# A change to a kernel

A Trainium2 kernel in raw Bass for eight cores. Each change is traced through the code before it is run; then its result is given, and at the end why.

## The inputs

From the reference program:

~~~python
kernel_name = 'mk_prb_d1_jaxref_1024_aeea22'
def setup_inputs(seed: int = 0):
    np.random.seed(seed)
    _w = jnp.asarray
    def _L0_attn_setup():
        import jax, jax.numpy as jnp
        import numpy as np
        NUM_HEADS = 16
        ENCODER_DIM = 1024
        HEAD_DIM = ENCODER_DIM // NUM_HEADS
        BATCH, SEQ_LEN = (2, 2048)
        def alibi_slopes(num_heads):
            x = (2.0 ** 8) ** (1.0 / num_heads)
            return jnp.asarray([1.0 / x ** (i + 1) for i in range(num_heads)], dtype=jnp.float32)
        key = jax.random.key(seed)
        ks = jax.random.split(key, 9)
        d = ENCODER_DIM
        s = 0.02
        return {'inputs': jax.random.normal(ks[0], (BATCH, SEQ_LEN, d), dtype=jnp.float32), 'Wq': jax.random.normal(ks[1], (d, d), dtype=jnp.float32) * s, 'bq': jax.random.normal(ks[2], (d,), dtype=jnp.float32) * s, 'Wk': jax.random.normal(ks[3], (d, d), dtype=jnp.float32) * s, 'bk': jax.random.normal(ks[4], (d,), dtype=jnp.float32) * s, 'Wv': jax.random.normal(ks[5], (d, d), dtype=jnp.float32) * s, 'bv': jax.random.normal(ks[6], (d,), dtype=jnp.float32) * s, 'Wo': jax.random.normal(ks[7], (d, d), dtype=jnp.float32) * s, 'bo': jax.random.normal(ks[8], (d,), dtype=jnp.float32) * s}
    _L0_attn_in = _L0_attn_setup()
    def _L0_ffn_setup():
        import jax, jax.numpy as jnp
        import numpy as np
        D_IN, D_HID = (1024, 4096)
        def _ternary(key, shape):
            return jax.random.randint(key, shape, -1, 2).astype(jnp.float32)
        def _tlin(x, w, s):
            return jnp.einsum('bsi,oi->bso', x, w) * s
        key = jax.random.key(seed)
        ks = jax.random.split(key, 12)
        inv = lambda fan: 1.0 / np.sqrt(fan).astype(np.float32)
        return {'x': jax.random.normal(ks[0], (4, 2048, D_IN), dtype=jnp.float32), 'w1_w': _ternary(ks[1], (D_HID, D_IN)), 'w1_s': jax.random.uniform(ks[2], (D_HID,), dtype=jnp.float32) * inv(D_IN), 'w2_w': _ternary(ks[3], (D_HID, D_IN)), 'w2_s': jax.random.uniform(ks[4], (D_HID,), dtype=jnp.float32) * inv(D_IN), 'h1_w': _ternary(ks[5], (D_HID, D_HID)), 'h1_s': jax.random.uniform(ks[6], (D_HID,), dtype=jnp.float32) * inv(D_HID), 'h2_w': _ternary(ks[7], (D_HID, D_HID)), 'h2_s': jax.random.uniform(ks[8], (D_HID,), dtype=jnp.float32) * inv(D_HID), 'w3_w': _ternary(ks[9], (D_IN, D_HID)), 'w3_s': jax.random.uniform(ks[10], (D_IN,), dtype=jnp.float32) * inv(D_HID)}
    _L0_ffn_in = _L0_ffn_setup()
    _d = {
        "L0_attn_inputs": _L0_attn_in["inputs"],
        "L0_attn_Wq": _L0_attn_in["Wq"],
        "L0_attn_bq": _L0_attn_in["bq"],
        "L0_attn_Wk": _L0_attn_in["Wk"],
        "L0_attn_bk": _L0_attn_in["bk"],
        "L0_attn_Wv": _L0_attn_in["Wv"],
        "L0_attn_bv": _L0_attn_in["bv"],
        "L0_attn_Wo": _L0_attn_in["Wo"],
        "L0_attn_bo": _L0_attn_in["bo"],
        "L0_ffn_w1_w": _L0_ffn_in["w1_w"],
        "L0_ffn_w1_s": _L0_ffn_in["w1_s"],
        "L0_ffn_w2_w": _L0_ffn_in["w2_w"],
        "L0_ffn_w2_s": _L0_ffn_in["w2_s"],
        "L0_ffn_h1_w": _L0_ffn_in["h1_w"],
        "L0_ffn_h1_s": _L0_ffn_in["h1_s"],
        "L0_ffn_h2_w": _L0_ffn_in["h2_w"],
        "L0_ffn_h2_s": _L0_ffn_in["h2_s"],
        "L0_ffn_w3_w": _L0_ffn_in["w3_w"],
        "L0_ffn_w3_s": _L0_ffn_in["w3_s"],
    }
    _x0 = _d["L0_attn_inputs"]
    _d["L0_attn_inputs"] = jax.random.normal(jax.random.fold_in(jax.random.key(seed), 1), (4, 4096, 1024), dtype=_x0.dtype)
    del _x0
    return _d
~~~

## The kernel

This version passes the check below. Parts that the changes do not touch are left out, as marked.

~~~python
import math
from contextlib import ExitStack
import numpy as np
import concourse.bass as bass
import concourse.mybir as mybir
from concourse.bass_utils import run_bass_kernel_spmd
F32 = mybir.dt.float32
BF16 = mybir.dt.bfloat16
AF = mybir.ActivationFunctionType
ALU = mybir.AluOpType
B, S, E, H, D = 4, 4096, 1024, 16, 64
DH, QC, NKT = 4096, 2048, 32
THRESH = 64.0
EPS = 1e-5
_xb = (2.0 ** 8) ** (1.0 / H)
SLOPES32 = [float(np.float32(1.0 / _xb ** (i + 1))) for i in range(H)]
def _kt0(h):
    lo = 3968.0 - THRESH / SLOPES32[h]
    return 0 if lo <= 0 else min(NKT - 1, int(math.ceil(lo / 128.0)))
KT0 = [_kt0(h) for h in range(H)]
NP = H // 2
PK0 = [min(KT0[2 * P], KT0[2 * P + 1]) for P in range(NP)]
P0 = [min(P for P in range(NP) if PK0[P] <= kt) for kt in range(NKT)]
KOFF = [sum(NKT - PK0[p] for p in range(P)) * 128 for P in range(NP)]
NPT = sum(NKT - k for k in PK0)
VOFF = [sum(NP - P0[k] for k in range(kt)) * 132 for kt in range(NKT)]
PAIR_ORDER = [7, 0, 6, 1, 5, 2, 4, 3]
BASE = 16512
XN_AT, XIN_AT, V_AT, K_AT, Q_AT, TAB_AT = 0, 65536, 81376, 116224, 150016, 182784
DYN_AT = TAB_AT + 3840
TOK = [(0, 342), (1024, 1366), (684, 1708)]
HN = [342, 342, 340]
A_SZ = 16 * 342 * 2
RAW_AT, T_AT, G_AT, X_AT = 76608, 92992, 125824, 169600
SLOT_OF = [i % 7 if i < 14 else (i - 14) % 3 for i in range(NKT)]
SLOT_NEXT = [next((j for j in range(i + 1, NKT) if SLOT_OF[j] == SLOT_OF[i]), None) for i in range(NKT)]
SLOT_USE = [sum(SLOT_OF[j] == SLOT_OF[i] for j in range(i + 1)) for i in range(NKT)]
def v_units(kt, hf):
    pa = max(P0[kt], 4 * hf)
    return [("V", kt, pa, 4 * hf + 4)] if pa < 4 * hf + 4 else []
def k_units(c, hf):
    return [("K", P, c, 0) for P in range(4 * hf + 3, 4 * hf - 1, -1) if PK0[P] < 4 * c + 4]
def tile_units(kt):
    u = v_units(kt, 1) + v_units(kt, 0)
    return u + k_units(kt // 4, 1) + k_units(kt // 4, 0) if kt % 4 == 0 else u
AFTER = [[] for _ in range(NKT)]
# ... lines 47 to 53 left out
UNITS = [u for a in AFTER for u in a]
UNIT0 = [sum(len(a) for a in AFTER[:i]) for i in range(NKT)]
NU = len(UNITS)
V_DONE = {kt: max(n for n, u in enumerate(UNITS) if u[0] == "V" and u[1] == kt) + 1 for kt in range(NKT)}
BATCHES = [[(qc, P, k) for k in range(kt, min(kt + 2, NKT))]
           for qc in range(4) for P in PAIR_ORDER for kt in range(PK0[P], NKT, 2)]
NB = len(BATCHES)
def sides(P, kt):
    return [s for s in (0, 1) if kt >= KT0[2 * P + s]]
# ... lines 63 to 68 left out
NS = _n
GROUP = {(qc, P): qc * NP + k for qc in range(4) for k, P in enumerate(PAIR_ORDER)}
G_END = {GROUP[qc, P]: N0[qc, P, NKT - 1] + len(sides(P, NKT - 1)) for qc in range(4) for P in range(NP)}
G_OF = {GROUP[k]: k for k in GROUP}
G_BATCH = {GROUP[qc, P]: b + 1 for b, evs in enumerate(BATCHES) for qc, P, kt in evs if kt == NKT - 1}
G_DONE = {b: g for g, b in G_BATCH.items()}
EXPS, PAIR_OF, M_OF, M_TR = [], {}, {}, {}
# ... lines 76 to 92 left out
NM = _m
def filler_order():
    fill, ffn = [], [(k, u) for u in range(128) for k in ("w1", "w2")]
    urgent, todo = [], 0
    for b in range(NB):
        if b - 4 in G_DONE and G_DONE[b - 4] % NP == NP - 1:
            urgent += [("wo", G_DONE[b - 4] // NP * 8 + fo) for fo in range(8)]
        if urgent:
            fill.append(urgent.pop(0))
        else:
            fill.append(ffn[todo])
            todo += 1
    return fill + ffn[todo:] + [("wo", 24 + fo) for fo in range(8)]
FILL = filler_order()
NF = len(FILL)
FIDX = {t: f for f, t in enumerate(FILL)}
F_BANKS = [[6, 7][f % 2] if f < NB else [6, 7, 0, 1, 2, 3][(f - NB) % 6] for f in range(NF)]
F_LAST = {bk: max(f for f in range(NF) if F_BANKS[f] == bk) for bk in (0, 1, 2, 3, 6, 7)}
F_PREV = [max([g for g in range(f) if F_BANKS[g] == F_BANKS[f]], default=None) for f in range(NF)]
def store_pieces(tc):
    got = []
    for p in range(3):
        for t in range(2):
            a, b = max(tc * 512, TOK[p][t]), min(tc * 512 + 512, TOK[p][t] + HN[p])
            if a < b:
                got.append((p, t, a, b))
    return got
def u_of(u):
    return u // 2, 2 * (u // 64) + u % 2
HO_CNT = [sum(len(store_pieces(u_of(v)[1])) for v in range(u % 3, u + 1, 3)) for u in range(128)]
HO_END = [[HO_CNT[max(v for v in range(64 * T + 64) if v % 3 == k)] for k in range(3)] for T in range(2)]
def ac_of(w):
    return w % 2 if w < 24 else w - 24
AC_CNT = [sum(ac_of(v) == ac_of(w) for v in range(w + 1)) for w in range(32)]
LAYERS = [(p, y, j) for p in range(3) for y, m in ((0, 16), (1, 16), (2, 4)) for j in range(m)]
NJ = len(LAYERS)
JOF = {k: J for J, k in enumerate(LAYERS)}
HCNT = [sum(LAYERS[i][1] < 2 for i in range(J)) for J in range(NJ)]
OPS = ["h11", "h21", "h22", "t1", "t2", "t3", "t4"]
PRODUCTS = ["h11", "h21", "t4", "t2", "t3", "t1", "h22"]
C11, U2, U3, C21, U4, C22, C12 = range(7)
FREES = [None, C11, C21, U2, U3, C22, C12]
RESULTS = [("c11", C11, 0, 0), ("c21", C21, 1, 0), ("c22", C22, 1, 1), ("c12", C12, 0, 1)]
def build_nc():
    nc = bass.Bass("TRN2", target_bir_lowering=False)
    es = ExitStack()
    xk = nc.dram_tensor("xk", [NKT, 128, E], F32, kind="ExternalInput").ap()
    xT = nc.dram_tensor("xT", [8, 128, QC], F32, kind="ExternalInput").ap()
    WD = {n: nc.dram_tensor(n, [E, E], F32, kind="ExternalInput").ap() for n in ("Wq", "Wk", "Wv", "Wo")}
    cvec = nc.dram_tensor("cvec", [128, 200], F32, kind="ExternalInput").ap()
    w12 = nc.dram_tensor("w12", [32, 128, 2, 8, 128], F32, kind="ExternalInput").ap()
    h1sl = nc.dram_tensor("h1sl", [32, 128, 32, 128], F32, kind="ExternalInput").ap()
    h2sl = nc.dram_tensor("h2sl", [32, 128, 32, 128], F32, kind="ExternalInput").ap()
    w3sl = nc.dram_tensor("w3sl", [8, 128, 32, 128], F32, kind="ExternalInput").ap()
    out = nc.dram_tensor("out", [8, 128, QC], F32, kind="ExternalOutput").ap()
    h_d = nc.dram_tensor("h_d", [3, 2, 128, 32, 342], BF16, kind="Internal").ap()
    w3_d = nc.dram_tensor("w3_d", [8, 128, 32, 128], BF16, kind="Internal").ap()
    nc.alloc_sbuf_tensor("arena", [128, 106368], BF16)
    def sb(name, shape, dt, at):
        return nc.alloc_sbuf_tensor_at(name, shape, dt, offset=BASE + at).ap()
    XN = sb("XN", [128, 2, 2, 8, 1024], BF16, XN_AT)
    V = sb("V", [128, NPT * 132], BF16, V_AT)
    K = sb("K", [128, NPT * 128], BF16, K_AT)
    Q = sb("Q", [128, 4, 8, 512], BF16, Q_AT)
    Wk = sb("Wk", [128, 8, 1024], BF16, Q_AT)
    Wv = sb("Wv", [128, 8, 1024], BF16, Q_AT + 16384)
    cv = sb("cv", [128, 200], F32, TAB_AT)
    p2 = sb("p2", [128, 512], F32, TAB_AT + 800)
    ws = sb("ws", [128, 64], F32, TAB_AT + 2848)
    idb = sb("idb", [128, 128], BF16, TAB_AT + 3104)
    st = sb("st", [128, 4, 16], F32, TAB_AT + 3360)
    eps = sb("eps", [128, 1], F32, TAB_AT + 3616)
    xin = [sb(f"xin{i}", [128, 1024], F32, DYN_AT + 4096 * i if i < 3 else XIN_AT + 2048 + 4096 * (i - 3))
           for i in range(7)]
    xnb = [sb(f"xnb{i}", [128, 1024], BF16, DYN_AT + 12288 + 2048 * i if i < 2 else XIN_AT) for i in range(3)]
    idf = sb("idf", [128, 128], F32, DYN_AT + 24576)
    XV = [sb(f"XV{i}", [128, 8, 128], BF16, DYN_AT + 16384 + 2048 * i) for i in range(4)]
    Wq = sb("Wq", [128, 8, 1024], BF16, 49152)
    eT = [sb(f"eT{i}", [128, 1024], BF16, DYN_AT + 2048 * i if i < 3 else 47104) for i in range(4)]
    C = [sb(f"C{i}", [128, 4, 2, 64], BF16, DYN_AT + 6144 + 1024 * i) for i in range(2)]
    RC = sb("RC", [128, 2, 2, 4], F32, DYN_AT + 8192)
    DN = sb("DN", [128, 2, 2, 4], F32, DYN_AT + 8256)
    TH = [sb(f"TH{i}", [128, 512], F32, DYN_AT + 14336 + 2048 * i) for i in range(2)]
    HO = [sb(f"HO{i}", [128, 512], BF16, DYN_AT + 18432 + 1024 * i) for i in range(3)]
    AC = [sb(f"AC{i}", [128, 512], F32, DYN_AT + 21504 + 2048 * i if i < 2 else 32768 + 2048 * (i - 2))
          for i in range(8)]
    W12 = [sb(f"W12{i}", [128, 2, 8, 128], BF16, 32768 + 4096 * i) for i in range(3)]
    Wo = sb("Wo", [128, 8, 1024], BF16, 49152)
    SETS = [{k: sb("B" + k, [128, 16, 342], BF16, at) for k, at in (
        ("t2", T_AT), ("t4", T_AT + A_SZ), ("t3", T_AT + 2 * A_SZ), ("h11", G_AT), ("h21", G_AT + A_SZ),
        ("h22", G_AT + 2 * A_SZ), ("t1", G_AT + 3 * A_SZ))},
        {k: sb("A" + k, [128, 16, 342], BF16, A_SZ * i) for i, k in enumerate(OPS)}]
    QW = {k: [sb(f"W{k}{i}", [128, 16, 128], BF16, at) for i, at in enumerate(two)] for k, two in (
        ("11", (RAW_AT, DYN_AT + 9632)), ("12", (RAW_AT + 4096, DYN_AT + 13728)),
        ("21", (RAW_AT + 8192, DYN_AT + 17824)), ("22", (RAW_AT + 12288, X_AT + 8192)))}
    X1 = sb("X1", [128, 16, 128], BF16, X_AT)
    X2 = sb("X2", [128, 16, 128], BF16, X_AT + 4096)
    R = {k: sb("R" + k, [128, 342], F32, DYN_AT + 1376 * i)
         for i, k in enumerate(("p1", "u2", "u3", "c11", "c12", "c21", "c22"))}
    TF = [sb(f"TF{i}", [128, 342], F32, TAB_AT + 800 + 1376 * i) for i in range(2)]
    PS2 = [nc.alloc_psum_tensor(f"PS{i}", [128, 1024], F32).ap() for i in range(4)]
    BK = [PS2[i // 2][:, (i % 2) * 512:(i % 2 + 1) * 512] for i in range(8)]
    def sem(n):
        return es.enter_context(nc.semaphore(n))
    l_cv = sem("l_cv")
    l_x = [sem(f"l_x{i}") for i in range(7)]
    l_wv = [sem(f"l_wv{i}") for i in range(2)]
    l_wk = [sem(f"l_wk{i}") for i in range(2)]
    l_wq, l_wo = sem("l_wq"), sem("l_wo")
    l_w12 = [sem(f"l_w12{i}") for i in range(3)]
    l_ho = [sem(f"l_ho{i}") for i in range(3)]
    l_ac = [sem(f"l_ac{i}") for i in range(8)]
    l_g = [sem(f"l_g{i}") for i in range(8)]
    l_cp = sem("l_cp")
    l_w3 = [sem(f"l_w3{i}") for i in range(8)]
    l_q = {k: [sem(f"l_q{k}{i}") for i in range(2)] for k in QW}
    l_o = [sem(f"l_o{i}") for i in range(4)]
    s_idf, s_sel, s_idb = sem("s_idf"), sem("s_sel"), sem("s_idb")
    s_bn, s_ag, s_sd, s_rc, s_ap = sem("s_bn"), sem("s_ag"), sem("s_sd"), sem("s_rc"), sem("s_ap")
    s_tr, s_ev, s_xv, s_u, s_ue = sem("s_tr"), sem("s_ev"), sem("s_xv"), sem("s_u"), sem("s_ue")
    s_p2, s_F, s_tab, s_ones, s_hi, s_den = (sem(k) for k in ("s_p2", "s_F", "s_tab", "s_ones", "s_hi", "s_den"))
    s_q, s_qa, s_qd = sem("s_q"), sem("s_qa"), sem("s_qd")
    s_qk, s_exp, s_av, s_ca, s_cb = sem("s_qk"), sem("s_exp"), sem("s_av"), sem("s_ca"), sem("s_cb")
    s_dn, s_rd, s_tp = sem("s_dn"), sem("s_rd"), sem("s_tp")
    s_f, s_th, s_tm, s_fd = sem("s_f"), sem("s_th"), sem("s_tm"), sem("s_fd")
    s_gs, s_pr, s_sm, s_p1, s_cm = sem("s_gs"), sem("s_pr"), sem("s_sm"), sem("s_p1"), sem("s_cm")
    s_ac, s_df, s_ct = sem("s_ac"), sem("s_df"), sem("s_ct")
    F = p2.rearrange("p (h k) -> p h k", k=NKT)
    def v_at(kt, P):
        return VOFF[kt] + (P - P0[kt]) * 132
    def side_bank(s):
        return BK[4 + s][:, 0:264].rearrange("p (b c) -> p b c", c=66)
    def tile_at(n):
        return BK[M_OF[n] % 2 * 2 + PAIR_OF[n][1]]
    def exp_at(n):
        x, i = PAIR_OF[n]
        return eT[x % 4][:, 512 * i:512 * i + 512]
    def own(d, qc):
        return XN[:, 0, qc // 2, d, (qc % 2) * 512:(qc % 2 + 1) * 512]
    def xn_at(kt):
        c0 = (kt % 16) * 64
        return XN[:, :, kt // 16, :, c0:c0 + 64]
    def unit_bank(n):
        return 3 + n % 5
    def q_evict_count(m, par):
        return sum(PAIR_ORDER[v % 8] % 2 == par for v in range(m + 1))
    Q_LAST = {unit_bank(NU + m): m for m in range(27, 32)}
    def operands(p, y):
        return SETS[(p + y) % 2]
    def arrived(e, k, J):
        e.wait_ge(l_q[k][J % 2], 16 * (J // 2 + 1))
    def tensor_program(e):
# ... lines 245 to 275 left out
        def q_evicted(m):
            if PAIR_ORDER[m % 8] % 2 == 0:
                e.wait_ge(s_qa, q_evict_count(m, 0))
            else:
                e.wait_ge(s_qd, q_evict_count(m, 1))
# ... lines 281 to 314 left out
        def scores(qc, P, kt):
# ... lines 316 to 323 left out
            for k, s in enumerate(sides(P, kt)):
                e.matmul(tile_at(n + k), K[64 * s:64 * s + 64, ko:ko + 128],
                         Q[64 * s:64 * s + 64, qc, P, :], start=True, stop=True,
                         tile_position=(64 * s, 0)).then_inc(s_qk, 1)
        def values(qc, P, kt):
            n, g = N0[qc, P, kt], GROUP[qc, P]
            for k, s in enumerate(sides(P, kt)):
                first = kt == KT0[2 * P + s]
                e.wait_ge(s_exp, M_OF[n + k] + 1)
                if first and g:
                    e.wait_ge((s_ca, s_cb)[s], g)
                elif first:
                    q_evicted(Q_LAST[4 + s])
                vo = v_at(kt, P) + 66 * s
                for qb in range(4):
                    t = e.matmul(side_bank(s)[:, qb, :], exp_at(n + k)[:, 128 * qb:128 * qb + 128], V[:, vo:vo + 66],
                                 start=(first and qb == 0), stop=(kt == NKT - 1), skip_group_check=True)
                t.then_inc(s_av, 1)
        def transposed(g):
            e.wait_ge(s_exp, M_TR[g] - 1)
            e.wait_ge(s_cb, g + 1)
            bank = BK[M_TR[g] % 2 * 2].bitcast(BF16)
            for qb in range(4):
                t = e.transpose(bank[:, 128 * qb:128 * qb + 128], C[g % 2][:, qb, :, :].rearrange("p s r -> p (s r)"), idb[:, :])
            t.then_inc(s_tp, 1)
        e.wait_ge(s_den, 32)
        e.wait_ge(s_ue, NU)
        for b in range(NB + 1):
# ... lines 352 to 360 left out
            if len(prev) == 2:
                values(*prev[1])
            if b - 1 in G_DONE:
                transposed(G_DONE[b - 1])
# ... lines 365 to 372 left out
        for J, (p, y, j) in enumerate(LAYERS):
            n, ops = HN[p], operands(p, y)
            W = [QW[k][J % 2] for k in ("11", "12", "22")] + [X2, QW["21"][J % 2], X1, QW["12"][J % 2]]
            for r in range(7):
                q = 7 * J + r
                bank = BK[q % 8]
                if q < 8:
                    if q in F_LAST:
# ... lines 381 to 387 left out
                if r < 3:
                    arrived(e, ("11", "12", "22")[r], J)
                else:
                    e.wait_ge(s_sm, 8 * J + (4, 6, 2, 8)[r - 3])
                if j == 0 and y == 0:
                    if r < 2:
                        e.wait_ge(l_g[2 + 4 * r], 16 * (p + 1))
                        e.wait_ge(l_g[3 + 4 * r], 16 * (p + 1))
                    else:
                        e.wait_ge(s_gs, 16 * p + (12, 8, 4, 16, 0)[r - 2])
                elif j == 0 and r in (0, 1, 3, 4, 6):
                    e.wait_ge(s_ct, 5 * HCNT[J] - {0: 4, 1: 3, 3: 0, 4: 1, 6: 2}[r])
                elif j == 0:
                    e.wait_ge(s_df, 4 * HCNT[J] - {2: 0, 5: 2}[r])
                for c in range(16):
                    m = e.matmul(bank[:, 0:n], W[r][:, c, :], ops[PRODUCTS[r]][:, c, 0:n], start=(c == 0), stop=(c == 15))
                m.then_inc(s_pr, 1)
    def scalar_program(e):
        def deviation(i):
            s = st[:, i % 4, :]
            e.wait_ge(s_ag, i + 1)
            e.activation(s[:, 14:15], s[:, 13:14], AF.Sqrt, bias=eps[:, 0:1], scale=1.0).then_inc(s_sd, 1)
        e.wait_ge(l_cv, 16)
        for i in range(3):
            deviation(i)
        for i in range(NKT):
# ... lines 414 to 418 left out
            if i == 1:
                e.wait_ge(s_p2, 16)
                e.activation(p2[:, :], p2[:, :], AF.Exp, bias=0.0, scale=1.0).then_inc(s_F, 1)
            if i == 2:
                e.wait_ge(s_F, 1)
            for n, (kind, a, b, c) in enumerate(AFTER[i], UNIT0[i]):
                bank = BK[unit_bank(n)]
                e.wait_ge(s_u, n + 1)
                if kind == "V":
# ... lines 428 to 433 left out
                else:
# ... lines 435 to 437 left out
                    e.activation(K[:, ko:ko + w].rearrange("p (t h r) -> p h t r", h=2, r=64),
                                 bank[:, 0:w].rearrange("p (h t r) -> p h t r", h=2, r=64), AF.Identity,
                                 bias=cv[:, P:P + 1], scale=1.0).then_inc(s_ue, 1)
        e.wait_ge(s_u, NU)
        for m in range(32):
            qc, P = m // 8, PAIR_ORDER[m % 8]
            if P % 2 == 0:
                e.wait_ge(s_q, m + 1)
                e.activation(Q[:, qc, P, :], BK[unit_bank(NU + m)], AF.Identity, bias=cv[:, 8 + P:9 + P],
                             scale=1.0).then_inc(s_qa, 1)
        def gate(f):
            kind, k = FILL[f]
            if kind == "w1":
                j, tc = u_of(k)
                e.wait_ge(s_f, f + 1)
                if k >= 2:
                    e.wait_ge(s_fd, FIDX["w2", k - 2] + 1)
                e.activation(TH[k % 2][:, :], BK[F_BANKS[f]], AF.Tanh, bias=0.0,
                             scale=ws[:, j % 32:j % 32 + 1]).then_inc(s_th, 1)
        e.wait_ge(s_q, 32)
        e.wait_ge(s_tab, 1)
        def context(g):
            qc, P = G_OF[g]
            e.wait_ge(s_tp, g + 1)
            e.activation(Q[:, qc, P, :], BK[M_TR[g] % 2 * 2].bitcast(BF16)[:, 0:512], AF.Identity,
                         bias=cv[:, 144 + P:145 + P], scale=1.0).then_inc(s_exp, 1)
        for b in range(NB + 1):
            if b < NB:
                for n, k in EXPS[b]:
                    e.wait_ge(s_qk, n + k)
                    e.activation(eT[PAIR_OF[n][0] % 4][:, 0:512 * k], PS2[M_OF[n] % 2][:, 0:512 * k], AF.Exp,
                                 bias=0.0, scale=0.125).then_inc(s_exp, 1)
            if b - 1 in G_DONE:
                context(G_DONE[b - 1])
# ... lines 472 to 478 left out
        def result(J, r):
            p, y, j = LAYERS[J]
            name, of, hf, t = RESULTS[r]
            n, R_ = HN[p], R[RESULTS[r][0]]
            e.wait_ge(s_cm, 7 * J + of + 1)
            if y < 2:
                c0 = (80, 112)[y] + j + 16 * hf
                e.activation(R_[:, 0:n], R_[:, 0:n], AF.Gelu, bias=0.0, scale=cv[:, c0:c0 + 1]).then_inc(s_ac, 1)
            else:
                c0 = 160 + j + 4 * hf
                e.activation(R_[:, 0:n], R_[:, 0:n], AF.Identity, bias=0.0, scale=cv[:, c0:c0 + 1]).then_inc(s_ac, 1)
        for J, (p, y, j) in enumerate(LAYERS):
            n, into = HN[p], operands(p, y + 1)
            e.wait_ge(s_pr, 7 * J + 1)
            if J:
                e.wait_ge(s_cm, 7 * (J - 1) + U2 + 1)
            else:
                e.wait_ge(s_av, NS)
            e.copy(R["p1"][:, 0:n], BK[7 * J % 8][:, 0:n]).then_inc(s_p1, 1)
            for r in range(4):
                result(J, r)
                if y < 2 and r < 3:
                    e.wait_ge(s_ac, 4 * J + r + 1)
                    e.copy(into[("h11", "h21", "h22")[r]][:, j, 0:n], R[RESULTS[r][0]][:, 0:n]).then_inc(s_ct, 1)
            if y < 2:
                e.wait_ge(s_df, 4 * HCNT[J] + 1)
                e.copy(into["t3"][:, j, 0:n], TF[0][:, 0:n]).then_inc(s_ct, 1)
                e.wait_ge(s_df, 4 * HCNT[J] + 3)
                e.copy(into["t2"][:, j, 0:n], TF[1][:, 0:n]).then_inc(s_ct, 1)
    def vector_program(e):
        def statistics(i):
            s, x = st[:, i % 4, :], xin[SLOT_OF[i]]
            e.wait_ge(l_x[SLOT_OF[i]], 16 * SLOT_USE[i])
            if i >= 4:
                e.wait_ge(s_ap, i - 3)
            e.bn_stats(s[:, 0:6], x[:, 0:512])
            e.bn_stats(s[:, 6:12], x[:, 512:1024]).then_inc(s_bn, 1)
            e.wait_ge(s_bn, i + 1)
            e.bn_aggr(s[:, 12:14], s[:, 0:12]).then_inc(s_ag, 1)
        def normalise(i):
            s = st[:, i % 4, :]
            e.wait_ge(s_sd, i + 1)
            e.reciprocal(s[:, 15:16], s[:, 14:15]).then_inc(s_rc, 1)
            e.wait_ge(s_rc, i + 1)
            if i >= 3:
                e.wait_ge(s_tr, i - 2)
            e.tensor_scalar(xnb[i % 3][:, :], xin[SLOT_OF[i]][:, :], s[:, 12:13], s[:, 15:16],
                            ALU.subtract, ALU.mult).then_inc(s_ap, 1)
# ... lines 527 to 532 left out
        for i in range(NKT):
# ... lines 534 to 537 left out
            if i == 1:
                e.wait_ge(l_cv, 16)
                for h in range(H):
                    e.tensor_scalar(p2[:, h * 32:(h + 1) * 32], cv[:, 168:200], -4095.0, SLOPES32[h],
                                    ALU.add, ALU.mult).then_inc(s_p2, 1)
                e.tensor_scalar(ws[:, 0:32], cv[:, 16:48], 0.5, None, ALU.mult).then_inc(s_ones, 1)
                e.wait_ge(s_ones, 1)
                e.tensor_tensor(ws[:, 32:64], ws[:, 0:32], cv[:, 48:80], ALU.mult).then_inc(s_tab, 1)
        e.wait_ge(s_F, 1)
        e.wait_ge(s_tr, NKT)
# ... lines 548 to 555 left out
        for m in range(32):
            qc, P = m // 8, PAIR_ORDER[m % 8]
            if P % 2 == 1:
                e.wait_ge(s_q, m + 1)
                e.tensor_scalar(Q[:, qc, P, :], BK[unit_bank(NU + m)], cv[:, 8 + P:9 + P], None,
                                ALU.add).then_inc(s_qd, 1)
        def normalised(g):
            e.wait_ge(s_av, G_END[g])
            if g >= 2:
                e.wait_ge(s_tp, g - 1)
            for s in range(2):
                e.tensor_reduce(DN[:, g % 2, s, :], side_bank(s)[:, :, 64:66], mybir.AxisListType.X, ALU.add).then_inc(s_dn, 1)
            for s in range(2):
                e.wait_ge(s_dn, 2 * g + s + 1)
# ... lines 570 to 575 left out
        def finish_fill(f):
            kind, k = FILL[f]
            bank = BK[F_BANKS[f]]
            if kind == "w1":
                e.wait_ge(s_th, k + 1)
                e.scalar_tensor_tensor(TH[k % 2][:, :], TH[k % 2][:, :], 1.0, bank, ALU.add, ALU.mult).then_inc(s_fd, 1)
            elif kind == "w2":
                hid = u_of(k)[0] % 32
                e.wait_ge(s_f, f + 1)
                e.wait_ge(s_fd, FIDX["w1", k] + 1)
                if k >= 3:
                    e.wait_ge(l_ho[k % 3], 16 * HO_CNT[k - 3])
                e.scalar_tensor_tensor(HO[k % 3][:, :], bank, ws[:, 32 + hid:33 + hid], TH[k % 2][:, :],
                                       ALU.mult, ALU.mult).then_inc(s_fd, 1)
            else:
                fo, a = k % 8, ac_of(k)
                e.wait_ge(s_f, f + 1)
                if AC_CNT[k] > 1:
                    e.wait_ge(l_ac[a], 16 * (AC_CNT[k] - 1))
                e.tensor_scalar(AC[a][:, :], bank, cv[:, 152 + fo:153 + fo], None, ALU.add).then_inc(s_fd, 1)
        e.wait_ge(s_q, 32)
        for b in range(NB + 1):
# ... lines 598 to 601 left out
        def operand_sums(p, k):
            ops, what, c = operands(p, 0), k // 4, slice(4 * (k % 4), 4 * (k % 4) + 4)
            half = k % 4 // 2
            h11, h21, h22, h12 = [ops[x][:, c, :] for x in ("h11", "h21", "h22", "t1")]
            if what == 0:
                e.wait_ge(l_g[0 + half], 16 * (p + 1))
                e.wait_ge(l_g[4 + half], 16 * (p + 1))
                e.tensor_tensor(ops["t3"][:, c, :], h22, h12, ALU.subtract).then_inc(s_gs, 1)
            elif what == 1:
                e.wait_ge(l_g[2 + half], 16 * (p + 1))
                e.wait_ge(s_gs, 16 * p + k - 3)
                e.tensor_tensor(ops["t2"][:, c, :], ops["t3"][:, c, :], h11, ALU.add).then_inc(s_gs, 1)
            elif what == 2:
                e.wait_ge(l_g[6 + half], 16 * (p + 1))
                e.wait_ge(s_gs, 16 * p + k - 3)
                e.tensor_tensor(ops["t4"][:, c, :], ops["t2"][:, c, :], h21, ALU.subtract).then_inc(s_gs, 1)
            else:
                e.wait_ge(s_gs, 16 * p + k - 11)
                e.tensor_tensor(ops["t1"][:, c, :], h12, h11, ALU.subtract).then_inc(s_gs, 1)
        e.wait_ge(s_av, NS)
        for f in range(NB, NF):
            finish_fill(f)
            operand_sums(0, f - NB)
        def half_sum(J, k, h):
            if J == NJ:
                return
            r = slice(8 * h, 8 * h + 8)
            w11, w12_, w21, w22 = [QW[x][J % 2][:, r, :] for x in ("11", "12", "21", "22")]
            s1, s2 = X1[:, r, :], X2[:, r, :]
            if k == 1:
                if h == 0:
                    arrived(e, "21", J)
                    arrived(e, "22", J)
                    if J:
                        e.wait_ge(s_pr, 7 * (J - 1) + 6)
                    else:
                        e.wait_ge(s_f, NF)
                e.tensor_tensor(s1, w21, w22, ALU.add).then_inc(s_sm, 1)
            elif k == 2:
                if h == 0:
                    arrived(e, "11", J)
                    if J:
                        e.wait_ge(s_pr, 7 * (J - 1) + 4)
                e.wait_ge(s_sm, 8 * J + 1 + h)
                e.tensor_tensor(s2, s1, w11, ALU.subtract).then_inc(s_sm, 1)
            elif k == 3:
                e.tensor_tensor(w21, w11, w21, ALU.subtract).then_inc(s_sm, 1)
            else:
                if h == 0:
                    arrived(e, "12", J)
                    e.wait_ge(s_pr, 7 * J + 2)
                e.wait_ge(s_sm, 8 * J + 3 + h)
                e.tensor_tensor(w12_, w12_, s2, ALU.subtract).then_inc(s_sm, 1)
        def combine(J, dst, a, prod, op):
            n = HN[LAYERS[J][0]]
            bank = BK[(7 * J + prod) % 8]
            e.wait_ge(s_pr, 7 * J + prod + 1)
            e.tensor_tensor(R[dst][:, 0:n], R[a][:, 0:n], bank[:, 0:n], op).then_inc(s_cm, 1)
        def result_used(J, r):
            if LAYERS[J][1] == 2:
                e.wait_ge(l_o[r], 16 * (J + 1 - HCNT[J]))
            elif r < 3:
                e.wait_ge(s_ct, 5 * HCNT[J] + r + 1)
            else:
                e.wait_ge(s_df, 4 * HCNT[J] + 2)
        for k in range(2):
            for h in range(2):
                half_sum(0, k + 1, h)
        for J, (p, y, j) in enumerate(LAYERS):
            n, c, into = HN[p], 7 * J, operands(p, y + 1)
            extra = iter(range(16)) if y == 2 and p < 2 else iter(())
            def some(m):
                for _ in range(m):
                    k = next(extra_all, None)
                    if k is not None:
                        operand_sums(p + 1, k)
            if y == 2 and j == 0:
                extra_all = extra
            elif y < 2:
                extra_all = iter(())
            e.wait_ge(s_p1, J + 1)
            if J:
                result_used(J - 1, 0)
            combine(J, "c11", "p1", 1, ALU.add)
            for k in (3, 4):
                for h in range(2):
                    half_sum(J, k, h)
            if j:
                some(2)
            if J:
                e.wait_ge(s_cm, c - 7 + U4 + 1)
            combine(J, "u2", "p1", 3, ALU.add)
            e.wait_ge(s_cm, c + U2 + 1)
            if J:
                e.wait_ge(s_cm, c - 7 + C22 + 1)
            combine(J, "u3", "u2", 4, ALU.add)
            e.wait_ge(s_cm, c + U3 + 1)
            if J:
                result_used(J - 1, 1)
            combine(J, "c21", "u3", 2, ALU.subtract)
            if j:
                some(2)
            if J:
                result_used(J - 1, 3)
            combine(J, "c12", "u2", 5, ALU.add)
            if J:
                result_used(J - 1, 2)
            combine(J, "c22", "u3", 5, ALU.add)
            half_sum(J + 1, 1, 0)
            half_sum(J + 1, 1, 1)
            e.wait_ge(s_cm, c + U4 + 1)
            combine(J, "c12", "c12", 6, ALU.add)
            half_sum(J + 1, 2, 0)
            if y < 2:
                d = 4 * HCNT[J]
                h11, h12, h21, h22 = [R[x][:, 0:n] for x in ("c11", "c12", "c21", "c22")]
                t3, t2 = TF[0][:, 0:n], TF[1][:, 0:n]
                e.wait_ge(s_ac, 4 * J + 4)
                if d:
                    e.wait_ge(s_ct, 5 * HCNT[J])
                e.tensor_tensor(t3, h22, h12, ALU.subtract).then_inc(s_df, 1)
                e.tensor_tensor(into["t1"][:, j, 0:n], h12, h11, ALU.subtract).then_inc(s_df, 1)
                e.wait_ge(s_df, d + 1)
                e.tensor_tensor(t2, t3, h11, ALU.add).then_inc(s_df, 1)
                e.wait_ge(s_df, d + 3)
                e.tensor_tensor(into["t4"][:, j, 0:n], t2, h21, ALU.subtract).then_inc(s_df, 1)
            half_sum(J + 1, 2, 1)
            if y == 2 and j == 3:
                some(16)
    def gpsimd_program(e):
        e.wait_ge(s_idf, 1)
# ... lines 733 to 735 left out
        e.tensor_copy(idb[:, :], idf[:, :]).then_inc(s_idb, 1)
        def load_kv_weights(hf):
            c = slice(512 * hf, 512 * hf + 512)
            e.dma_start(Wv[:, :, c], WD["Wv"][:, c].rearrange("(d p) j -> p d j", p=128)).then_inc(l_wv[hf], 16)
            e.dma_start(Wk[:, :, c], WD["Wk"][:, c].rearrange("(d p) j -> p d j", p=128)).then_inc(l_wk[hf], 16)
        load_kv_weights(1)
        for i in range(NKT):
# ... lines 743 to 754 left out
        def load_gated(j):
            e.dma_start(W12[j % 3][:, :, :, :], w12[j % 32]).then_inc(l_w12[j % 3], 16)
# ... lines 757 to 761 left out
        def load_quarter(k, J):
            _, y, j = LAYERS[J]
            slab = (h1sl, h2sl, w3_d)[y][j + (int(k[0]) - 1) * (16, 16, 4)[y]]
            if y == 2:
                e.wait_ge(l_w3[j + (int(k[0]) - 1) * 4], 16)
            c = 16 * (int(k[1]) - 1)
            e.dma_start(QW[k][J % 2][:, :, :], slab[:, c:c + 16, :]).then_inc(l_q[k][J % 2], 16)
        def after_fill(f):
            kind, k = FILL[f]
            j = k // 2
            if kind == "w2" and k % 2 == 1:
                e.wait_ge(s_f, f + 1)
                if j + 3 < 64:
                    load_gated(j + 3)
                if j % 8 == 5:
                    e.dma_start(w3_d[j // 8], w3sl[j // 8]).then_inc(l_w3[j // 8], 16)
            elif kind == "wo":
                if k == 0:
                    e.wait_ge(l_cp, 16 * 8)
                e.wait_ge(s_fd, f + 1)
                e.dma_start(out[k % 8][:, k // 8 * 512:k // 8 * 512 + 512], AC[ac_of(k)][:, :],
                            accum_op=ALU.add).then_inc(l_ac[ac_of(k)], 16)
        for b in range(NB + 1):
            if b in G_DONE and G_OF[G_DONE[b]] == (3, 4):
                e.wait_ge(s_av, G_END[G_DONE[b]])
                for k in ("11", "12", "22", "21"):
                    load_quarter(k, 0)
            if b < NB:
                after_fill(b)
        for f in range(NB, NF):
            after_fill(f)
        e.wait_ge(s_f, NF)
        e.wait_ge(s_fd, NF)
        for q in range(3):
            e.wait_ge(l_ho[q], 16 * HO_END[1][q])
        for a in range(8):
            e.wait_ge(l_ac[a], 16 * AC_CNT[24 + a])
        for k in ("11", "12", "22", "21"):
            load_quarter(k, 1)
        def store_result(J, r):
            p, y, j = LAYERS[J]
            if y == 2:
                name, _, hf, t = RESULTS[r]
                e.wait_ge(s_ac, 4 * J + r + 1)
                e.dma_start(out[j + 4 * hf][:, TOK[p][t]:TOK[p][t] + HN[p]], R[name][:, 0:HN[p]],
                            accum_op=ALU.add).then_inc(l_o[r], 16)
        for J in range(NJ):
            if J + 2 < NJ:
                e.wait_ge(s_pr, 7 * J + 1)
                e.wait_ge(s_sm, 8 * J + 6)
                load_quarter("11", J + 2)
            store_result(J, 0)
# ... lines 814 to 824 left out
    def sync_program(e):
        def load_x(i):
            e.dma_start(xin[SLOT_OF[i]][:, :], xk[31 - i]).then_inc(l_x[SLOT_OF[i]], 16)
        e.dma_start(cv[:, :], cvec).then_inc(l_cv, 16)
        for i in range(3):
            load_x(i)
# ... lines 831 to 842 left out
        def after_fill(f):
            kind, k = FILL[f]
            if kind == "w2":
                j, tc = u_of(k)
                e.wait_ge(s_fd, f + 1)
                for p, t, a, b in store_pieces(tc):
                    e.dma_start(h_d[p][t][:, j % 32, a - TOK[p][t]:b - TOK[p][t]],
                                HO[k % 3][:, a - tc * 512:b - tc * 512]).then_inc(l_ho[k % 3], 16)
        def load_gated_values(p):
            ops = operands(p, 0)
            for half in range(2):
                c = slice(8 * half, 8 * half + 8)
                for q, (k, hf, t) in enumerate((("t1", 0, 1), ("h11", 0, 0), ("h22", 1, 1), ("h21", 1, 0))):
                    e.dma_start(ops[k][:, c, 0:HN[p]], h_d[p][t][:, 16 * hf + 8 * half:16 * hf + 8 * half + 8, 0:HN[p]]
                                ).then_inc(l_g[2 * q + half], 16)
        for b in range(NB + 1):
            if b in G_DONE and G_OF[G_DONE[b]] == (3, 5):
                e.wait_ge(s_av, G_END[G_DONE[b]])
                e.wait_ge(s_f, FIDX["wo", 23] + 1)
                for q in range(3):
                    e.wait_ge(l_ho[q], 16 * HO_END[0][q])
                load_gated_values(0)
            if b < NB:
                after_fill(b)
        for f in range(NB, NF):
            after_fill(f)
        for q in range(3):
            e.wait_ge(l_ho[q], 16 * HO_END[1][q])
        for p in range(2):
            e.wait_ge(s_pr, 7 * JOF[p, 2, 0])
            load_gated_values(p + 1)
        e.wait_ge(l_cp, 16 * 8)
        for a in range(8):
            e.wait_ge(l_ac[a], 16 * AC_CNT[24 + a])
        for r in range(4):
            e.wait_ge(l_o[r], 16 * 12)
    with nc.Block() as blk:
        @blk.sync
        def _(e):
            sync_program(e)
        @blk.gpsimd
        def _(e):
            gpsimd_program(e)
        @blk.tensor
        def _(e):
            tensor_program(e)
        @blk.scalar
        def _(e):
            scalar_program(e)
        @blk.vector
        def _(e):
            vector_program(e)
    es.close()
    return nc
def own_rows(par):
    return (np.arange(NKT)[:, None] * 128 + par * 64 + np.arange(64)[None, :]).reshape(-1)
# ... lines 899 to 901 left out
    def col(n, k):
        return np.asarray(ins[n], f32).reshape(k, 128).T
    def slab(w):
        o, i = w.shape
        return np.ascontiguousarray(np.asarray(w, f32).reshape(o // 128, 128, i // 128, 128).transpose(0, 3, 2, 1))
# ... lines 907 to 920 left out
        for at, n, k in ((0, "L0_attn_bk", 8), (8, "L0_attn_bq", 8), (16, "L0_ffn_w1_s", 32),
                         (48, "L0_ffn_w2_s", 32), (80, "L0_ffn_h1_s", 32), (112, "L0_ffn_h2_s", 32),
                         (144, "L0_attn_bv", 8), (152, "L0_attn_bo", 8), (160, "L0_ffn_w3_s", 8)):
# ... lines 924 to 930 left out
def kernel(**inputs):
    in_maps = make_inputs(inputs)
    nc = build_nc()
    res = run_bass_kernel_spmd(nc, in_maps, core_ids=list(range(8)))
    o = np.empty((B, S, E), dtype=np.float32)
    for c in range(8):
        o[c // 2, own_rows(c % 2)] = res.results[c]["out"].reshape(E, QC).T
    return o
~~~

## The check

Each version is built for the chip and then run in the instruction-level simulator with its race detector on. The run must end, and the outputs must be finite and agree with the reference within bounds. A version can fail by a data race, a semaphore race, a deadlock, NaN or inf, wrong values, a read of memory that it has not written, or a refusal by the build. The simulator fills memory that was never written with NaN and refuses most reads of bytes that still belong to an earlier tile.

## Change 1, to the kernel above

~~~diff
--- before.py
+++ after.py
@@ -119,8 +119,9 @@
     return got
 def u_of(u):
     return u // 2, 2 * (u // 64) + u % 2
-HO_CNT = [sum(len(store_pieces(u_of(v)[1])) for v in range(u % 3, u + 1, 3)) for u in range(128)]
-HO_END = [[HO_CNT[max(v for v in range(64 * T + 64) if v % 3 == k)] for k in range(3)] for T in range(2)]
+NHO = 8
+HO_CNT = [sum(len(store_pieces(u_of(v)[1])) for v in range(u % NHO, u + 1, NHO)) for u in range(128)]
+HO_END = [[HO_CNT[max(v for v in range(64 * T + 64) if v % NHO == k)] for k in range(NHO)] for T in range(2)]
 def ac_of(w):
     return w % 2 if w < 24 else w - 24
 AC_CNT = [sum(ac_of(v) == ac_of(w) for v in range(w + 1)) for w in range(32)]
@@ -132,6 +133,12 @@
 PRODUCTS = ["h11", "h21", "t4", "t2", "t3", "t1", "h22"]
 C11, U2, U3, C21, U4, C22, C12 = range(7)
 FREES = [None, C11, C21, U2, U3, C22, C12]
+OB_OF, OB_USE = {}, {}
+for _J, (_p, _y, _j) in enumerate(LAYERS):
+    for _r in range(4 if _y == 2 else 0):
+        OB_OF[_J, _r] = (4 * _j + _r) % 5
+        OB_USE[_J, _r] = sum(i == OB_OF[_J, _r] for i in OB_OF.values()) - 1
+OB_ALL = [sum(i == k for i in OB_OF.values()) for k in range(5)]
 RESULTS = [("c11", C11, 0, 0), ("c21", C21, 1, 0), ("c22", C22, 1, 1), ("c12", C12, 0, 1)]
 def build_nc():
     nc = bass.Bass("TRN2", target_bir_lowering=False)
@@ -173,7 +180,8 @@
     RC = sb("RC", [128, 2, 2, 4], F32, DYN_AT + 8192)
     DN = sb("DN", [128, 2, 2, 4], F32, DYN_AT + 8256)
     TH = [sb(f"TH{i}", [128, 512], F32, DYN_AT + 14336 + 2048 * i) for i in range(2)]
-    HO = [sb(f"HO{i}", [128, 512], BF16, DYN_AT + 18432 + 1024 * i) for i in range(3)]
+    HO = [sb(f"HO{i}", [128, 512], BF16, DYN_AT + (18432 + 1024 * i if i < 3 else 8448 + 1024 * (i - 3)))
+          for i in range(NHO)]
     AC = [sb(f"AC{i}", [128, 512], F32, DYN_AT + 21504 + 2048 * i if i < 2 else 32768 + 2048 * (i - 2))
           for i in range(8)]
     W12 = [sb(f"W12{i}", [128, 2, 8, 128], BF16, 32768 + 4096 * i) for i in range(3)]
@@ -190,6 +198,8 @@
     R = {k: sb("R" + k, [128, 342], F32, DYN_AT + 1376 * i)
          for i, k in enumerate(("p1", "u2", "u3", "c11", "c12", "c21", "c22"))}
     TF = [sb(f"TF{i}", [128, 342], F32, TAB_AT + 800 + 1376 * i) for i in range(2)]
+    OB = [sb(f"OB{i}", [128, 342], F32, at) for i, at in enumerate(
+        (DYN_AT + 21920, TAB_AT + 800, TAB_AT + 2176, DYN_AT + 23296, DYN_AT + 24672))]
     PS2 = [nc.alloc_psum_tensor(f"PS{i}", [128, 1024], F32).ap() for i in range(4)]
     BK = [PS2[i // 2][:, (i % 2) * 512:(i % 2 + 1) * 512] for i in range(8)]
     def sem(n):
@@ -200,13 +210,13 @@
     l_wk = [sem(f"l_wk{i}") for i in range(2)]
     l_wq, l_wo = sem("l_wq"), sem("l_wo")
     l_w12 = [sem(f"l_w12{i}") for i in range(3)]
-    l_ho = [sem(f"l_ho{i}") for i in range(3)]
+    l_ho = [sem(f"l_ho{i}") for i in range(NHO)]
     l_ac = [sem(f"l_ac{i}") for i in range(8)]
     l_g = [sem(f"l_g{i}") for i in range(8)]
     l_cp = sem("l_cp")
     l_w3 = [sem(f"l_w3{i}") for i in range(8)]
     l_q = {k: [sem(f"l_q{k}{i}") for i in range(2)] for k in QW}
-    l_o = [sem(f"l_o{i}") for i in range(4)]
+    l_o = [sem(f"l_o{i}") for i in range(5)]
     s_idf, s_sel, s_idb = sem("s_idf"), sem("s_sel"), sem("s_idb")
     s_bn, s_ag, s_sd, s_rc, s_ap = sem("s_bn"), sem("s_ag"), sem("s_sd"), sem("s_rc"), sem("s_ap")
     s_tr, s_ev, s_xv, s_u, s_ue = sem("s_tr"), sem("s_ev"), sem("s_xv"), sem("s_u"), sem("s_ue")
@@ -391,8 +401,8 @@
                     e.wait_ge(s_sm, 8 * J + (4, 6, 2, 8)[r - 3])
                 if j == 0 and y == 0:
                     if r < 2:
-                        e.wait_ge(l_g[2 + 4 * r], 16 * (p + 1))
-                        e.wait_ge(l_g[3 + 4 * r], 16 * (p + 1))
+                        e.wait_ge(l_g[4 + 2 * r], 16 * (p + 1))
+                        e.wait_ge(l_g[5 + 2 * r], 16 * (p + 1))
                     else:
                         e.wait_ge(s_gs, 16 * p + (12, 8, 4, 16, 0)[r - 2])
                 elif j == 0 and r in (0, 1, 3, 4, 6):
@@ -486,7 +496,11 @@
                 e.activation(R_[:, 0:n], R_[:, 0:n], AF.Gelu, bias=0.0, scale=cv[:, c0:c0 + 1]).then_inc(s_ac, 1)
             else:
                 c0 = 160 + j + 4 * hf
-                e.activation(R_[:, 0:n], R_[:, 0:n], AF.Identity, bias=0.0, scale=cv[:, c0:c0 + 1]).then_inc(s_ac, 1)
+                i = OB_OF[J, r]
+                e.wait_ge(s_df, 4 * HCNT[J])
+                if OB_USE[J, r]:
+                    e.wait_ge(l_o[i], 16 * OB_USE[J, r])
+                e.activation(OB[i][:, 0:n], R_[:, 0:n], AF.Identity, bias=0.0, scale=cv[:, c0:c0 + 1]).then_inc(s_ac, 1)
         for J, (p, y, j) in enumerate(LAYERS):
             n, into = HN[p], operands(p, y + 1)
             e.wait_ge(s_pr, 7 * J + 1)
@@ -583,9 +597,9 @@
                 hid = u_of(k)[0] % 32
                 e.wait_ge(s_f, f + 1)
                 e.wait_ge(s_fd, FIDX["w1", k] + 1)
-                if k >= 3:
-                    e.wait_ge(l_ho[k % 3], 16 * HO_CNT[k - 3])
-                e.scalar_tensor_tensor(HO[k % 3][:, :], bank, ws[:, 32 + hid:33 + hid], TH[k % 2][:, :],
+                if k >= NHO:
+                    e.wait_ge(l_ho[k % NHO], 16 * HO_CNT[k - NHO])
+                e.scalar_tensor_tensor(HO[k % NHO][:, :], bank, ws[:, 32 + hid:33 + hid], TH[k % 2][:, :],
                                        ALU.mult, ALU.mult).then_inc(s_fd, 1)
             else:
                 fo, a = k % 8, ac_of(k)
@@ -605,10 +619,10 @@
             h11, h21, h22, h12 = [ops[x][:, c, :] for x in ("h11", "h21", "h22", "t1")]
             if what == 0:
                 e.wait_ge(l_g[0 + half], 16 * (p + 1))
-                e.wait_ge(l_g[4 + half], 16 * (p + 1))
+                e.wait_ge(l_g[2 + half], 16 * (p + 1))
                 e.tensor_tensor(ops["t3"][:, c, :], h22, h12, ALU.subtract).then_inc(s_gs, 1)
             elif what == 1:
-                e.wait_ge(l_g[2 + half], 16 * (p + 1))
+                e.wait_ge(l_g[4 + half], 16 * (p + 1))
                 e.wait_ge(s_gs, 16 * p + k - 3)
                 e.tensor_tensor(ops["t2"][:, c, :], ops["t3"][:, c, :], h11, ALU.add).then_inc(s_gs, 1)
             elif what == 2:
@@ -659,7 +673,7 @@
             e.tensor_tensor(R[dst][:, 0:n], R[a][:, 0:n], bank[:, 0:n], op).then_inc(s_cm, 1)
         def result_used(J, r):
             if LAYERS[J][1] == 2:
-                e.wait_ge(l_o[r], 16 * (J + 1 - HCNT[J]))
+                e.wait_ge(s_ac, 4 * J + r + 1)
             elif r < 3:
                 e.wait_ge(s_ct, 5 * HCNT[J] + r + 1)
             else:
@@ -686,8 +700,7 @@
             for k in (3, 4):
                 for h in range(2):
                     half_sum(J, k, h)
-            if j:
-                some(2)
+            some((0, 0, 2, 4)[j % 4])
             if J:
                 e.wait_ge(s_cm, c - 7 + U4 + 1)
             combine(J, "u2", "p1", 3, ALU.add)
@@ -699,8 +712,7 @@
             if J:
                 result_used(J - 1, 1)
             combine(J, "c21", "u3", 2, ALU.subtract)
-            if j:
-                some(2)
+            some((0, 0, 2, 4)[j % 4])
             if J:
                 result_used(J - 1, 3)
             combine(J, "c12", "u2", 5, ALU.add)
@@ -719,6 +731,9 @@
                 e.wait_ge(s_ac, 4 * J + 4)
                 if d:
                     e.wait_ge(s_ct, 5 * HCNT[J])
+                if y == 0 and j == 0 and p:
+                    for i in (1, 2):
+                        e.wait_ge(l_o[i], 16 * sum(OB_OF[k] == i for k in OB_OF if k[0] < J))
                 e.tensor_tensor(t3, h22, h12, ALU.subtract).then_inc(s_df, 1)
                 e.tensor_tensor(into["t1"][:, j, 0:n], h12, h11, ALU.subtract).then_inc(s_df, 1)
                 e.wait_ge(s_df, d + 1)
@@ -773,8 +788,8 @@
                 e.wait_ge(s_f, f + 1)
                 if j + 3 < 64:
                     load_gated(j + 3)
-                if j % 8 == 5:
-                    e.dma_start(w3_d[j // 8], w3sl[j // 8]).then_inc(l_w3[j // 8], 16)
+                if j % 6 == 2 and j < 48:
+                    e.dma_start(w3_d[j // 6], w3sl[j // 6]).then_inc(l_w3[j // 6], 16)
             elif kind == "wo":
                 if k == 0:
                     e.wait_ge(l_cp, 16 * 8)
@@ -792,7 +807,7 @@
             after_fill(f)
         e.wait_ge(s_f, NF)
         e.wait_ge(s_fd, NF)
-        for q in range(3):
+        for q in range(NHO):
             e.wait_ge(l_ho[q], 16 * HO_END[1][q])
         for a in range(8):
             e.wait_ge(l_ac[a], 16 * AC_CNT[24 + a])
@@ -801,10 +816,11 @@
         def store_result(J, r):
             p, y, j = LAYERS[J]
             if y == 2:
-                name, _, hf, t = RESULTS[r]
+                _, _, hf, t = RESULTS[r]
                 e.wait_ge(s_ac, 4 * J + r + 1)
-                e.dma_start(out[j + 4 * hf][:, TOK[p][t]:TOK[p][t] + HN[p]], R[name][:, 0:HN[p]],
-                            accum_op=ALU.add).then_inc(l_o[r], 16)
+                i = OB_OF[J, r]
+                e.dma_start(out[j + 4 * hf][:, TOK[p][t]:TOK[p][t] + HN[p]], OB[i][:, 0:HN[p]],
+                            accum_op=ALU.add).then_inc(l_o[i], 16)
         for J in range(NJ):
             if J + 2 < NJ:
                 e.wait_ge(s_pr, 7 * J + 1)
@@ -847,26 +863,26 @@
                 e.wait_ge(s_fd, f + 1)
                 for p, t, a, b in store_pieces(tc):
                     e.dma_start(h_d[p][t][:, j % 32, a - TOK[p][t]:b - TOK[p][t]],
-                                HO[k % 3][:, a - tc * 512:b - tc * 512]).then_inc(l_ho[k % 3], 16)
+                                HO[k % NHO][:, a - tc * 512:b - tc * 512]).then_inc(l_ho[k % NHO], 16)
         def load_gated_values(p):
             ops = operands(p, 0)
             for half in range(2):
                 c = slice(8 * half, 8 * half + 8)
-                for q, (k, hf, t) in enumerate((("t1", 0, 1), ("h11", 0, 0), ("h22", 1, 1), ("h21", 1, 0))):
+                for q, (k, hf, t) in enumerate((("t1", 0, 1), ("h22", 1, 1), ("h11", 0, 0), ("h21", 1, 0))):
                     e.dma_start(ops[k][:, c, 0:HN[p]], h_d[p][t][:, 16 * hf + 8 * half:16 * hf + 8 * half + 8, 0:HN[p]]
                                 ).then_inc(l_g[2 * q + half], 16)
         for b in range(NB + 1):
             if b in G_DONE and G_OF[G_DONE[b]] == (3, 5):
                 e.wait_ge(s_av, G_END[G_DONE[b]])
                 e.wait_ge(s_f, FIDX["wo", 23] + 1)
-                for q in range(3):
+                for q in range(NHO):
                     e.wait_ge(l_ho[q], 16 * HO_END[0][q])
                 load_gated_values(0)
             if b < NB:
                 after_fill(b)
         for f in range(NB, NF):
             after_fill(f)
-        for q in range(3):
+        for q in range(NHO):
             e.wait_ge(l_ho[q], 16 * HO_END[1][q])
         for p in range(2):
             e.wait_ge(s_pr, 7 * JOF[p, 2, 0])
@@ -874,8 +890,8 @@
         e.wait_ge(l_cp, 16 * 8)
         for a in range(8):
             e.wait_ge(l_ac[a], 16 * AC_CNT[24 + a])
-        for r in range(4):
-            e.wait_ge(l_o[r], 16 * 12)
+        for i in range(5):
+            e.wait_ge(l_o[i], 16 * OB_ALL[i])
     with nc.Block() as blk:
         @blk.sync
         def _(e):
~~~

### Trace

1. The diff, hunk by hunk.
 - `NHO = 8`: the HO ring grows from 3 to 8 slots. `HO_CNT` and `HO_END` are recounted.
 - `OB_OF`, `OB_USE`, `OB_ALL`: a ring of 5 output buffers for y == 2.
 - `HO` 3..7 sit at DYN_AT + 8448 + 1024*(i-3). `OB` takes five addresses in the DYN and TAB areas.
 - Semaphores: `l_ho` 3 to 8, `l_o` 4 to 5.
 - `l_g` indices of h11 and h22 swap in the tensor waits, `operand_sums` and the sync loads.
 - Scalar `result` for y == 2 writes `OB[i]` behind `s_df` and `l_o` waits.
 - `result_used` for y == 2 waits on `s_ac` instead of `l_o`.
 - `some(...)` becomes (0, 0, 2, 4)[j % 4]. The vector engine gains an `l_o` wait before the TF tiles are written.
 - The w3 copies move to `j % 6 == 2 and j < 48`. The final waits use 8 and 5.

2. `l_g`. New order: t1 to 0,1; h22 to 2,3; h11 to 4,5; h21 to 6,7. Tensor r=0 needs h11 and waits `l_g[4]`, `l_g[5]`; r=1 needs h21 and waits 6, 7. `operand_sums` what 0 reads h22 and h12 (tile t1) behind 0+half and 2+half; what 1 reads h11 behind 4+half; what 2 reads h21 behind 6+half. All agree.

3. w3. j = 2, 8, ..., 44 gives j//6 = 0..7, eight copies, each with its own `l_w3`. `load_quarter` waits on that same index.

4. `some`. At y == 2 the trips are j=0: 0, j=1: 0, j=2: 2+2, j=3: 4+4, so 12, and `some(16)` takes the last 4. All 16 sums are made, in order, each behind its own `l_g` and `s_gs` waits.

5. OB addresses. OB0 is DYN 21920..23288, OB3 23296..24664, OB4 24672..26040. QW21[1] ends at 17824+4096 = 21920, so it does not touch OB0. In bytes, BASE 16512 + DYN_AT 186624 + 26040 = 229176, below 229376 (224 KiB) and below the arena end 16512 + 212736 = 229248. AC0 and AC1 share these bytes; gpsimd waits on all `l_ac` before the J=1 quarters, which tensor needs long before J=32, the first OB use. That use is ordered.

6. OB1 and OB2 are TF0 and TF1 (TAB 800 and 2176). Could scalar overwrite TF while the vector engine still reads it? `e.wait_ge(s_df, 4 * HCNT[J])` covers every vector use. In the other direction, at p = 1 and 2, j == 0, y == 0, the new waits on `l_o[1]` and `l_o[2]` cover all earlier stores. Both sides close.

7. OB counts. Per p the indices 0..15 mod 5 give 4, 3, 3, 3, 3, so `OB_ALL` = 12, 9, 9, 9, 9. Each rewrite waits for `16 * OB_USE`, so one store per semaphore is in flight. Result (J, r) waits on the store five results earlier, which gpsimd issues from a J-1 or J-2 pass; no cycle appears in the printed lines. R is now read only by scalar, so `s_ac` at 4J+r+1 suffices in `result_used`.

8. HO ring counting. k = 8 waits on slot 0 for `HO_CNT[0]`; k = 67 waits on slot 3 for `HO_CNT[59]`; k = 127 waits on slot 7 for `HO_CNT[119]`. Stores of k are issued only after that wait, so a full count means the earlier pieces landed.

9. HO bytes. HO3 8448..9472, HO4 9472..10496, HO5 10496..11520, HO6 11520..12544, HO7 12544..13568, relative to DYN_AT. Against the attention phase: eT ends at 6144, C at 8192, RC at 8256, DN at 8320, and TH starts at 14336, so the gap is free. xin2 and xnb0 there are finished with (`s_tr` at NKT, before Q). Against the layer phase: QW11[1] is 9632..13728, and gpsimd loads it only after all `l_ho` reach `HO_END[1]`. Ordered.

10. R also lies there: seven tiles of 1376 bytes. `c22` is index 6, so 8256..9624. It covers all of HO3 and the first 152 bytes of HO4. The old HO tiles at 18432..21504 did not meet R at all. Is the first write of `R["c22"]` ordered after the last stores out of HO3 and HO4?

11. Last users. KT0 gives PK0 = 30, 29, 27, 23, 15, 0, 0, 0, so 1+2+3+5+9+16+16+16 = 68 batches per qc and NB = 272. NF = 256 + 32 = 288. The first 272 fills hold 24 "wo" and 248 FFN fills, units 0..123. Unit 123 (slot 3) ends at f = 271, and unit 124 (slot 4) ends in the tail at f = 273. Their stores are sync DMAs reading HO3 and HO4, completing on `l_ho[3]` and `l_ho[4]`.

12. Who waits for those completions? Vector would wait only for units 131 and 132, which do not exist. Gpsimd waits `HO_END[1]` before `load_quarter(k, 1)`, and sync before loading p = 1. The p = 0 load waits only `HO_END[0]`, up to unit 59 for slot 3 and 60 for slot 4.

13. Vector's J = 0 path: `operand_sums(0, ...)` waits `l_g` of the p = 0 load, issued around batch 255, before the stores in question. `half_sum(0, ...)` waits `arrived` for J = 0, whose quarters are loaded in the batch loop, and `s_f` at NF. Then come c11, u2, u3, c21, c12, and `combine(J, "c22", "u3", 5, ALU.add)` behind `s_pr` 6. The first wait carrying gpsimd's `l_ho` knowledge is `arrived(e, "21", 1)` in `half_sum(J + 1, 1, 0)`, which comes after the c22 write.

14. Could tensor or scalar carry it? Tensor J = 0 waits J = 0 quarters, `l_g`, `s_gs` and `s_sm`; scalar waits `s_av` and `s_pr`. None descends from the last `l_ho` increments. The bank waits under `q in F_LAST` are left out; the diff changes none of them, and the diff converts every `l_ho` use to the new ring elsewhere. The Trainium skill's DMA page says that a DMA's data can be counted on only from its full completion semaphore, so the issue of later fills gives no order. In time the stores probably finish well before, but no semaphore says so.

15. Weighing. Counting, l_g, OB and w3 close. One fault remains: vector's first `R["c22"]` write against the sync DMA reads of HO3 (unit 123) and HO4 (unit 124), a write after read that nothing orders. A detector of ordering should report a data race; a check by elapsed time alone could let it through with right values. The forecast is a data race.

Verdict before the run: it fails with a data race (chance of passing: 20 in 100).

### Result

The version failed with a data race.

~~~text
RaceCondition: Single-core race (core 0)
WRITE(Rc22_131) without proper synchronization with prior op READ(HO3_84) that updates l_ho3 to 496, but this WRITE only waited on l_ho3 >= 480. The prior op is SDMA packets on HWDGE queue of SP (qSPDynamicHW) engines 0,1,2,3,4,5,6,7,8,9,10,11,12,13,14,15 (#295 on engine 0).
Prior Instruction I-598 :  SP DMACopy out=[dt.bfloat16@h_d_set+4212584:[[10944, 128], [1, 172]]] in=[dt.bfloat16@HO3_84_set:[[512, 128], [1, 172]]] queue=qSPDynamicHW mode=Copy oob_is_err=True cce_op=AluOpType.bypass single_packet=False ant_dge_precooked=True  update:S[l_ho3]+=16
Current Instruction I-32556 : DVE TensorTensor out=[dt.float32@Rc22_131_set:[[342, 128], [1, 342]]] in=[dt.float32@Ru3_127_set:[[342, 128], [1, 342]], dt.float32@PS2_set+512:[[1024, 128], [1, 342]]] op=AluOpType.add  update:S[s_cm]++1
~~~

## Trying a fix

Steps 10 to 13 found this. I-32556 writes `R["c22"]` at J = 0; I-598 is the first of unit 123's two stores, 30 to 31 pieces, hence 480 against 496. The repair waits for slots 3 and 4 at `HO_END[1]`, just before that write, covering HO4 too.

~~~diff
--- before.py
+++ after.py
@@ -719,4 +719,7 @@
             if J:
                 result_used(J - 1, 2)
+            else:
+                for q in (3, 4):
+                    e.wait_ge(l_ho[q], 16 * HO_END[1][q])
             combine(J, "c22", "u3", 5, ALU.add)
             half_sum(J + 1, 1, 0)
~~~

Both slots end at 32 pieces, so each wait needs 512, the semaphore's last value, and no later increment can race with it. The stores depend only on fills that the vector engine has already finished, so no cycle arises. HO5 to HO7 meet only quarters that gpsimd loads after every `l_ho` total. What remains is a second fault in the output ring or in left-out lines, which the stop at J = 0 would have hidden. Chance of passing: 87 in 100.

The patched version passed the check.

The pass confirms that the added wait on `l_ho[3]` orders the reported pair. `HO[4]` was never reported, so no run tested its wait alone, and the patched version was not run on a chip. The patch cures the fault and keeps the change; c22 at J = 0 loses its overlap with those stores. "HO5 to HO7 meet only quarters" holds only in the layer phase: they also lie on `xin2` and `xnb0`.

## Why change 1 failed

The deciding rule is the Trainium skill's DMA page: only the full completion semaphore shows that a DMA is done. Before the change the `HO` tiles lay at 18432..21504, clear of `R`, and gpsimd's `l_ho` waits guarded the quarters loaded there. A chip has no other ordering either, so `h_d` could receive `c22` bytes (not run on a chip).

The trace in hindsight. The forecast was right, by the reported cause. Steps 10 to 14 decided it: the byte overlap, unit 123 as the last user, and the missing wait before c22.

Step 7 is false: "waits on the store five results earlier", "from a J-1 or J-2 pass". That holds inside one p; at the next p slot 0 waits on index 15, one output result earlier (J = 68 against 35), and slots 1 to 4 reach back six. Step 7 also says "R is now read only by scalar"; vector's `combine` reads `R[a]`, for instance c12. Three smaller slips change nothing. Step 4 gives every sum both kinds of wait, but the t3 sums wait only on `l_g` and the t1 sums only on `s_gs`. Step 10's 1376 bytes is the spacing of the `R` tiles; each is 342·4 = 1368 bytes long, as its own 9624 shows. Step 14 leaves out scalar's `s_cm` waits, which carry only what vector had done or already knew.

The failing run settles step 14's doubt about the left-out bank waits: they did not order the pair. The patched version's pass shows no second fault behind the first.

To carry over. When a ring of DMA source buffers grows into bytes that a later phase reuses, check for each new slot that the first later writer is ordered, by its own wait or through another engine's, after that slot's final completion count, not merely after the count for its previous reuse.
